# A change to a kernel

A Trainium2 kernel in Tile. Each change is traced through the code before it is run; then its result is given, and at the end why.

## The inputs

The reference program's inputs, by name, type and shape:

~~~text
x: float32 [4, 512, 64, 64]
L0_conv_w_qkv: float32 [192, 512]
L0_conv_w_out: float32 [512, 64]
L0_conv_scale: float32 [1]
L1_conv_router_w: float32 [8, 512]
L1_conv_router_b: float32 [8]
L1_conv_w1: float32 [8, 128, 512, 1, 1]
L1_conv_w2: float32 [8, 128, 128, 3, 3]
L1_conv_w3: float32 [8, 512, 128, 1, 1]
L1_conv_g1: float32 [128]
L1_conv_b1: float32 [128]
L1_conv_m1: float32 [128]
L1_conv_v1: float32 [128]
L1_conv_g2: float32 [128]
L1_conv_b2: float32 [128]
L1_conv_m2: float32 [128]
L1_conv_v2: float32 [128]
L1_conv_g3: float32 [512]
L1_conv_b3: float32 [512]
L1_conv_m3: float32 [512]
L1_conv_v3: float32 [512]
L2_conv_Wq: float32 [64, 512]
L2_conv_bq: float32 [64]
L2_conv_Wk: float32 [64, 512]
L2_conv_bk: float32 [64]
L2_conv_Wv: float32 [512, 512]
L2_conv_bv: float32 [512]
L2_conv_gamma: float32 [1]
L3_conv_w_proj: float32 [1024, 512]
L3_conv_b_proj: float32 [1024]
L3_conv_discount: float32 [512]
L3_conv_gamma: float32 [1]
~~~

## The kernel

This version passes the check below. Parts that the changes do not touch are left out, as marked.

~~~python
from contextlib import ExitStack
import concourse.bass as bass
import concourse.tile as tile
from concourse import mybir
from concourse.masks import make_identity
from concourse._compat import with_exitstack
F32 = mybir.dt.float32
AF = mybir.ActivationFunctionType
ALU = mybir.AluOpType
AX = mybir.AxisListType
PSUM = bass.MemoryType.PSUM
B, C, H, W = 4, 512, 64, 64
P = 128
HW = H * W
NB = 512
NBLK = HW // NB
ROWS = NB // W
KC = C // P
D = 64
NT = HW // P
TPB = NB // P
NPAIR = NBLK // 2
E = 8
NPIECE = KC + 9 + KC
PW = W + 2
BIG = (H + 2) * PW
G1, B1, M1, V1, G2, B2, M2, V2 = range(8)
G3, B3, M3, V3 = 8, 12, 16, 20
BQK, BPROJ, DISC, RB, SCALE, GAM2, GAM3 = 24, 25, 33, 37, 45, 46, 47
BQ2, BK2 = 48, 49
NPRM = 50
SUM_LO, SUM_HI = 1e-26, 1e30
@with_exitstack
def unshifted(ctx: ExitStack, tc: tile.TileContext, fits, x, wqkv_t, wout_t, router_t,
                experts, wqk_t, wv_t, bv, wproj_t, prm, out):
    nc = tc.nc
    const = ctx.enter_context(tc.tile_pool(name="const", bufs=1))
    xpool = ctx.enter_context(tc.tile_pool(name="xpool", bufs=5))
    bigp = ctx.enter_context(tc.tile_pool(name="bigp", bufs=3))
    fourp = ctx.enter_context(tc.tile_pool(name="fourp", bufs=6))
    blkp = ctx.enter_context(tc.tile_pool(name="blkp", bufs=7))
    small = ctx.enter_context(tc.tile_pool(name="small", bufs=2))
    ps = ctx.enter_context(tc.tile_pool(name="ps", bufs=2, space=PSUM))
    def pair_psum(name):
        return ps.tile([P, 2, NB], F32, tag="s", name=name, bufs=3)
    def bank(name, shape=(P, NB)):
        return ps.tile(list(shape), F32, tag="acc", name=name)
    def four(name):
        return fourp.tile([P, 2, NB], F32, tag="four", name=name)
    def block(name, shape=(P, NB)):
        return blkp.tile(list(shape), F32, tag="blk", name=name)
    def flat(t):
        return t.rearrange("p h n -> p (h n)")
    def load_x(b):
        tiles = []
        for pr in range(NPAIR):
            t = xpool.tile([P, KC, 2 * NB], F32, tag="x", name=f"x_{b}_{pr}")
            nc.sync.dma_start(t, x[b, :, pr * 2 * NB:(pr + 1) * 2 * NB].rearrange("(kc p) n -> p kc n", p=P))
            tiles.append(t)
        return tiles
    wqkv_sb = const.tile([P, KC, 3 * D], F32, tag="wqkv", name="wqkv_sb")
    nc.sync.dma_start(wqkv_sb, wqkv_t.rearrange("(kc p) o -> p kc o", p=P))
    xs = load_x(0)
    prm_sb = const.tile([P, NPRM], F32, tag="prm", name="prm_sb")
    nc.sync.dma_start(prm_sb, prm)
    wout_sb = const.tile([P, C], F32, tag="wout", name="wout_sb")
    for h in range(2):
        nc.sync.dma_start(wout_sb[h * D:(h + 1) * D, :], wout_t)
    router_sb = const.tile([P, KC, E], F32, tag="router", name="router_sb")
    nc.sync.dma_start(router_sb, router_t.rearrange("(kc p) e -> p kc e", p=P))
    wqk_sb = const.tile([P, KC, 2 * D], F32, tag="wqk", name="wqk_sb")
    nc.sync.dma_start(wqk_sb, wqk_t.rearrange("(kc p) o -> p kc o", p=P))
    wv_sb = const.tile([P, KC, C], F32, tag="wv", name="wv_sb")
    nc.sync.dma_start(wv_sb, wv_t.rearrange("(kc p) o -> p kc o", p=P))
    bv_sb = const.tile([P, C], F32, tag="bv", name="bv_sb")
    nc.sync.dma_start(bv_sb, bv.to_broadcast([P, C]))
    wproj_sb = const.tile([P, KC, 2 * C], F32, tag="wproj", name="wproj_sb")
    nc.sync.dma_start(wproj_sb, wproj_t.rearrange("(kc p) o -> p kc o", p=P))
    def col(i, n=1):
        return prm_sb[:, i:i + n]
    ident = const.tile([P, P], F32, tag="ident", name="ident")
    make_identity(nc, ident)
    ones = const.tile([P, P], F32, tag="ones", name="ones")
    nc.gpsimd.memset(ones, 1.0)
    fold = const.tile([P, P], F32, tag="fold", name="fold")
    for h in range(2):
        nc.vector.tensor_tensor(fold[:, h * D:(h + 1) * D], ident[:, 0:D], ident[:, D:P], ALU.add)
    kbd = const.tile([P, P], F32, tag="kbd", name="kbd")
    nc.gpsimd.memset(kbd, 0.0)
    bn_s = const.tile([P, 6], F32, tag="bn_s", name="bn_s")
    bn_t = const.tile([P, 6], F32, tag="bn_t", name="bn_t")
    bn_v = const.tile([P, 6], F32, tag="bn_v", name="bn_v")
    groups = [(0, 1, G1, B1, M1, V1), (1, 1, G2, B2, M2, V2), (2, KC, G3, B3, M3, V3)]
    for j, n, _, _, _, v in groups:
        nc.vector.tensor_scalar(bn_v[:, j:j + n], col(v, n), 1e-5, None, ALU.add)
    nc.scalar.activation(bn_s, bn_v, AF.Sqrt)
    nc.vector.reciprocal(bn_v, bn_s)
    for j, n, g, be, m, _ in groups:
        nc.vector.tensor_tensor(bn_s[:, j:j + n], bn_v[:, j:j + n], col(g, n), ALU.mult)
        nc.vector.tensor_tensor(bn_v[:, j:j + n], bn_s[:, j:j + n], col(m, n), ALU.mult)
        nc.vector.tensor_tensor(bn_t[:, j:j + n], col(be, n), bn_v[:, j:j + n], ALU.subtract)
    stat = const.tile([P, 2, B * NPAIR], F32, tag="stat", name="stat")
    def layer0(b, xs):
        key = bigp.tile([P, HW], F32, tag="big", name=f"key_{b}")
        qv = bigp.tile([P, 2, NPAIR * NB], F32, tag="big", name=f"qv_{b}")
        qry = qv[:, 0, :]
        vt = qv[:, 1, :].rearrange("p (t d) -> p t d", d=D)
        ring4 = bigp.tile([P, 4, 2, NB], F32, tag="big", name=f"ring_{b}")
        ring = [ring4[:, i] for i in range(4)]
        ring += [fourp.tile([P, 2, NB], F32, tag="four", name=f"ring_{b}_{i}") for i in (4, 5)]
        pool_acc = small.tile([P, KC, NPAIR], F32, tag="pool_acc", name=f"pool_{b}")
        def project_in(y, col0, pr):
            for kc in range(KC):
                for h in range(2):
                    nc.tensor.matmul(y[h * D:(h + 1) * D, :], wqkv_sb[:, kc, col0:col0 + D],
                                     xs[pr][:, kc, h * NB:(h + 1) * NB], start=kc == 0, stop=kc == KC - 1)
        def v_transpose(pr, vv, vsb):
            tr = vv[:, 1, :].rearrange("p (j c) -> p j c", c=P)
            for j in range(TPB):
                nc.tensor.transpose(tr[:, j, :], vsb[:, j * P:(j + 1) * P], ident)
            t0 = pr * 2 * TPB
            nc.vector.tensor_copy(
                vt[:, t0:t0 + 2 * TPB, :].rearrange("p (h j) d -> p j h d", h=2),
                tr.rearrange("p j (h d) -> p j h d", h=2))
        pend = None
        for pr in range(NPAIR):
            kq = pair_psum(f"kq_{b}_{pr}")
            project_in(kq[:, 0, :], 0, pr)
            project_in(kq[:, 1, :], D, pr)
            for h in range(2):
                n0 = (2 * pr + h) * NB
                for to in range(2):
                    nc.scalar.copy(key[to * D:(to + 1) * D, n0:n0 + NB], kq[h * D:(h + 1) * D, 0, :])
            nc.vector.tensor_copy(qry[:, pr * NB:(pr + 1) * NB], kq[:, 1, :])
            vv = pair_psum(f"vv_{b}_{pr}")
            project_in(vv[:, 0, :], 2 * D, pr)
            vsb = block(f"vsb_{b}_{pr}")
            nc.vector.tensor_copy(vsb, vv[:, 0, :])
            if pend is not None:
                v_transpose(*pend)
            pend = (pr, vv, vsb)
        accs, avs = {}, {}
        def scores(i):
            pr, kt = divmod(i, NT)
            s = pair_psum(f"s_{b}_{i}")
            for h in range(2):
                r = slice(h * D, (h + 1) * D)
                nc.tensor.matmul(s[:, h, :], key[r, kt * P:(kt + 1) * P],
                                 qry[r, pr * NB:(pr + 1) * NB], start=True, stop=True)
            p = ring[i % 6]
            nc.scalar.activation(p, s, AF.Exp)
            if kt == 1:
                accs[pr] = four(f"acc_{b}_{pr}")
                nc.vector.tensor_tensor(accs[pr], ring[(i - 1) % 6], p, ALU.add)
            elif kt > 1:
                nc.vector.tensor_tensor(accs[pr], accs[pr], p, ALU.add)
        def values(i):
            pr, kt = divmod(i, NT)
            if kt == 0:
                avs[pr] = bank(f"av_{b}_{pr}")
            for h in range(2):
                nc.tensor.matmul(avs[pr][h * D:(h + 1) * D, :], vt[:, kt, :], ring[i % 6][:, h, :],
                                 start=kt == 0, stop=kt == NT - 1)
            return project(pr) if kt == NT - 1 else []
        def project(pr):
            av, acc = avs[pr], accs[pr]
            den = bank(f"den_{b}_{pr}")
            for h in range(2):
                nc.tensor.matmul(den[h * D:(h + 1) * D, :], ones[:, 0:D], acc[:, h, :],
                                 start=True, stop=True)
            av_sb = block(f"avsb_{b}_{pr}")
            nc.scalar.copy(av_sb, av)
            rec = block(f"rec_{b}_{pr}")
            nc.vector.reciprocal(rec, den)
            o = block(f"o_{b}_{pr}")
            nc.vector.tensor_tensor(o, av_sb, rec, ALU.mult)
            i = b * NPAIR + pr
            nc.vector.tensor_reduce(stat[:, 0, i:i + 1], rec, AX.X, ALU.max)
            nc.vector.tensor_reduce(stat[:, 1, i:i + 1], rec, AX.X, ALU.min)
            def out_step(m):
                y = pair_psum(f"y_{b}_{pr}_{m}")
                for h in range(2):
                    r = slice(h * D, (h + 1) * D)
                    nc.tensor.matmul(y[:, h, :], wout_sb[r, m * P:(m + 1) * P], o[r, :],
                                     start=True, stop=True)
                nc.vector.scalar_tensor_tensor(xs[pr][:, m, :], flat(y), col(SCALE), xs[pr][:, m, :],
                                               ALU.mult, ALU.add, accum_out=pool_acc[:, m, pr:pr + 1])
            return [lambda m=m: out_step(m) for m in range(KC)]
        groups = [range(i, min(i + 3, NPAIR * NT)) for i in range(0, NPAIR * NT, 3)]
        late = []
        for g in range(len(groups) + 1):
            if g < len(groups):
                for i in groups[g]:
                    scores(i)
                if g == 0:
                    v_transpose(*pend)
                if late and groups[g][0] % NT >= 6:
                    late.pop(0)()
            if g:
                for i in groups[g - 1]:
                    late += values(i)
        for step in late:
            step()
        return pool_acc
    def layer1(b, xs, pool_acc):
        pooled = small.tile([P, KC], F32, tag="pooled", name=f"pooled_{b}")
        nc.vector.tensor_reduce(pooled, pool_acc, AX.X, ALU.add)
        nc.vector.tensor_scalar(pooled, pooled, 1.0 / HW, None, ALU.mult)
        prod = small.tile([P, KC, E], F32, tag="prod", name=f"prod_{b}")
        logit = bank(f"logit_{b}", (P, E))
        for kc in range(KC):
            nc.vector.tensor_scalar(prod[:, kc, :], router_sb[:, kc, :], pooled[:, kc:kc + 1], None, ALU.mult)
            nc.tensor.matmul(logit, ones, prod[:, kc, :], start=kc == 0, stop=kc == KC - 1)
        rw = small.tile([P, E], F32, tag="rw", name=f"rw_{b}")
        nc.vector.tensor_tensor(rw, logit, col(RB, E), ALU.add)
        nc.scalar.activation(rw, rw, AF.Sigmoid)
        wcq = bigp.tile([P, NPIECE + 4 * NPAIR, P], F32, tag="big", name=f"wc_{b}")
        wc = wcq[:, 0:NPIECE, :]
        qs = wcq[:, NPIECE:, :].rearrange("p (a j) c -> p a (j c)", a=NPAIR)
        for i, (j, n) in enumerate(((0, 4), (4, 3), (7, 3), (10, 3), (13, 4))):
            pool, tag = ((xpool, "x"), (bigp, "big"))[i % 2]
            ex = pool.tile([P, 4, E, P], F32, tag=tag, name=f"ex_{b}_{j}")
            nc.sync.dma_start(ex[:, 0:n], experts[j:j + n].rearrange("n p e c -> p n e c"))
            acc = wc[:, j:j + n, :]
            nc.vector.tensor_scalar(acc, ex[:, 0:n, 0, :], rw[:, 0:1], None, ALU.mult)
            for e in range(1, E):
                nc.vector.scalar_tensor_tensor(acc, ex[:, 0:n, e, :], rw[:, e:e + 1], acc,
                                               ALU.mult, ALU.add)
        h1 = bigp.tile([P, H + 2, PW], F32, tag="big", name=f"h1_{b}")
        nc.gpsimd.memset(h1[:, 0, :], 0.0)
        nc.gpsimd.memset(h1[:, H + 1, :], 0.0)
        nc.gpsimd.memset(h1[:, 1:H + 1, 0:1], 0.0)
        nc.gpsimd.memset(h1[:, 1:H + 1, PW - 1:PW], 0.0)
        for pr in range(NPAIR):
            y = pair_psum(f"c1_{b}_{pr}")
            for h in range(2):
                for kc in range(KC):
                    nc.tensor.matmul(y[:, h, :], wc[:, kc, :], xs[pr][:, kc, h * NB:(h + 1) * NB],
                                     start=kc == 0, stop=kc == KC - 1)
            r0 = 1 + 2 * pr * ROWS
            nc.scalar.activation(h1[:, r0:r0 + 2 * ROWS, 1:1 + W],
                                 y.rearrange("p h (r w) -> p (h r) w", w=W), AF.Relu,
                                 bias=bn_t[:, 0:1], scale=bn_s[:, 0:1])
        def conv2(pr):
            y = pair_psum(f"c2_{b}_{pr}")
            for h in range(2):
                r0 = (2 * pr + h) * ROWS
                for t in range(9):
                    dy, dx = divmod(t, 3)
                    nc.tensor.matmul(y[:, h, :].rearrange("p (r w) -> p r w", w=W), wc[:, KC + t, :],
                                     h1[:, r0 + dy:r0 + ROWS + dy, dx:dx + W],
                                     start=t == 0, stop=t == 8)
            h2 = four(f"h2_{b}_{pr}")
            nc.scalar.activation(h2, y, AF.Relu, bias=bn_t[:, 1:2], scale=bn_s[:, 1:2])
            return h2
        def conv3(pr, h2):
            for m in range(KC):
                y = pair_psum(f"c3_{b}_{pr}_{m}")
                for h in range(2):
                    nc.tensor.matmul(y[:, h, :], wc[:, KC + 9 + m, :], h2[:, h, :], start=True, stop=True)
                xm = xs[pr][:, m, :]
                nc.vector.scalar_tensor_tensor(xm, flat(y), bn_s[:, 2 + m:3 + m], xm, ALU.mult, ALU.add)
                nc.scalar.activation(xm, xm, AF.Relu, bias=bn_t[:, 2 + m:3 + m])
        return conv2, conv3, qs
    def layer2(b, xs, conv2, conv3, qs):
        ks = small.tile([P, NPAIR], F32, tag="ks", name=f"ks_{b}")
        g = bank(f"g_{b}", (P, C))
        sp = bigp.tile([P, 4, 2, NB], F32, tag="big", name=f"sp_{b}")
        kts = {}
        def features(w, pair):
            z = pair_psum(f"z_{b}_{w}_{pair[0]}")
            for i, pr in enumerate(pair):
                for kc in range(KC):
                    for h in range(2):
                        nc.tensor.matmul(z[h * D:(h + 1) * D, i, :], wqk_sb[:, kc, w * D:(w + 1) * D],
                                         xs[pr][:, kc, h * NB:(h + 1) * NB], start=kc == 0, stop=kc == KC - 1)
            i = 2 * (len(kts) // 2 % 2)
            e, u = sp[:, i], sp[:, i + 1]
            pos, ln = four(f"pos_{b}_{w}_{pair[0]}"), four(f"ln_{b}_{w}_{pair[0]}")
            nc.scalar.activation(e, z, AF.Abs, bias=col(BQ2 + w))
            nc.scalar.activation(pos, z, AF.Relu, bias=col(BQ2 + w))
            nc.scalar.activation(e, e, AF.Exp, scale=-1.0)
            nc.vector.tensor_scalar(u, e, 1.0, None, ALU.add)
            nc.scalar.activation(ln, u, AF.Ln)
            nc.vector.scalar_tensor_tensor(u, u, -1.0, e, ALU.add, ALU.subtract)
            nc.vector.tensor_tensor(pos, pos, ln, ALU.add)
            for i, pr in enumerate(pair):
                if w:
                    k = block(f"k_{b}_{pr}")
                    nc.vector.scalar_tensor_tensor(k, pos[:, i, :], 1.0, u[:, i, :], ALU.mult, ALU.subtract,
                                                   accum_out=ks[:, pr:pr + 1])
                    kts[w, pr] = k
                else:
                    nc.vector.tensor_tensor(qs[:, pr, :], pos[:, i, :], u[:, i, :], ALU.subtract)
                    kts[w, pr] = None
        def key_transpose(pr):
            k = kts[1, pr]
            ktr = bank(f"ktr_{b}_{pr}", (P, TPB, P))
            for j in range(TPB):
                nc.tensor.transpose(ktr[:, j, :], k[:, j * P:(j + 1) * P], ident)
            kt = block(f"kt_{b}_{pr}", (P, TPB, P))
            nc.scalar.copy(kt, ktr)
            kts[pr] = kt
        moved = []
        def move(pr, j):
            xtr = pair_psum(f"xtr_{b}_{pr}_{j}")
            for h in range(2):
                n0 = h * NB + j * P
                for kc in range(KC):
                    nc.tensor.transpose(xtr[:, h, kc * P:(kc + 1) * P], xs[pr][:, kc, n0:n0 + P], ident)
            xt = four(f"xt_{b}_{pr}_{j}")
            (nc.scalar.copy if j % 2 else nc.vector.tensor_copy)(xt, xtr)
            moved.append(xt)
        def products(pr, between=()):
            between = list(between)
            for j in range(TPB):
                t = pr * TPB + j
                if j + 2 < TPB:
                    move(pr, j + 2)
                elif between:
                    between.pop(0)()
                xt = moved.pop(0)
                for h in range(2):
                    nc.tensor.matmul(g[h * D:(h + 1) * D, :], kts[pr][:, j, h * D:(h + 1) * D], xt[:, h, :],
                                     start=t == 0, stop=t == NPAIR * TPB - 1)
        def ahead(pr):
            return [lambda j=j: move(pr, j) for j in range(2)]
        h2 = {0: conv2(0), 1: conv2(1)}
        conv3(0, h2[0])
# ... lines 330 to 347 left out
        products(2, ahead(3))
        kfold = bank(f"kfold_{b}", (P, NPAIR))
        nc.tensor.matmul(kfold, fold, ks, start=True, stop=True)
        ksum = small.tile([P, 1], F32, tag="ksum", name=f"ksum_{b}")
        nc.vector.tensor_reduce(ksum, kfold, AX.X, ALU.add)
        for h in range(2):
            r = slice(h * D, (h + 1) * D)
            nc.vector.tensor_scalar(kbd[r, r], ones[r, 0:D], ksum[r, :], 1e-6, ALU.mult, ALU.add)
        def normed(pr):
            den = bank(f"den2_{b}_{pr}")
            nc.tensor.matmul(den, kbd, qs[:, pr, :], start=True, stop=True)
            nrm = block(f"nrm_{b}_{pr}")
            nc.vector.reciprocal(nrm, den)
            nc.vector.tensor_tensor(qs[:, pr, :], qs[:, pr, :], nrm, ALU.mult)
        products(3, [lambda: normed(0)])
        g_sb = block(f"gsb_{b}", (P, C))
        nc.scalar.copy(g_sb, g)
        gk = pair_psum(f"gk_{b}")
        for kc in range(KC):
            nc.tensor.matmul(gk[:, 0, kc * P:(kc + 1) * P], g_sb[:, kc * P:(kc + 1) * P], fold,
                             start=True, stop=True)
        gt = block(f"gt_{b}", (P, KC, P))
        nc.scalar.copy(gt, gk[:, 0, :].rearrange("p (kc c) -> p kc c", c=P))
        normed(1)
        kvp = gk[:, 1, :]
        for kc in range(KC):
            nc.tensor.matmul(kvp, gt[:, kc, :], wv_sb[:, kc, :], start=kc == 0, stop=kc == KC - 1)
        kv = small.tile([P, C], F32, tag="kv", name=f"kv_{b}", bufs=1)
        nc.vector.scalar_tensor_tensor(kv, bv_sb, ksum, kvp, ALU.mult, ALU.add)
        nc.vector.tensor_scalar(kv, kv, col(GAM2), None, ALU.mult)
        def add_values(pr):
            for m in range(KC):
                y = pair_psum(f"wv_{b}_{pr}_{m}")
                for h in range(2):
                    r = slice(h * D, (h + 1) * D)
                    nc.tensor.matmul(y[:, h, :], kv[r, m * P:(m + 1) * P], qs[r, pr, :],
                                     start=True, stop=True)
                xm = xs[pr][:, m, :]
                if m < KC - 1:
                    nc.vector.tensor_tensor(xm, flat(y), xm, ALU.add)
                else:
                    t = flat(four(f"wvt_{b}_{pr}"))
                    nc.scalar.copy(t, flat(y))
                    nc.gpsimd.tensor_tensor(xm, xm, t, ALU.add)
        return normed, add_values
    def layer3(b, xs, normed, add_values):
        def scanned(m):
            s = bigp.tile([P, HW], F32, tag="big", name=f"rows_{b}_{m}")
            t = bigp.tile([P, W, H], F32, tag="big", name=f"cols_{b}_{m}")
            disc = flat(four(f"disc_{b}_{m}"))
            nc.scalar.activation(disc, ones[:, 0:1].to_broadcast([P, 2 * NB]), AF.Copy, scale=col(DISC + m))
            nc.gpsimd.memset(disc.rearrange("p (r w) -> p r w", w=W)[:, :, 0:1], 0.0)
            for pr in range(NPAIR):
                if m == 0:
                    add_values(pr)
                    if pr + 2 < NPAIR:
                        normed(pr + 2)
                blk = slice(pr * 2 * NB, (pr + 1) * 2 * NB)
                y = pair_psum(f"ps_{b}_{m}_{pr}")
                for h in range(2):
                    for kc in range(KC):
                        nc.tensor.matmul(y[:, h, :], wproj_sb[:, kc, C + m * P:C + (m + 1) * P],
                                         xs[pr][:, kc, h * NB:(h + 1) * NB], start=kc == 0, stop=kc == KC - 1)
                nc.scalar.activation(s[:, blk], flat(y), AF.Identity, bias=col(BPROJ + KC + m))
                nc.vector.tensor_tensor_scan(s[:, blk], disc, s[:, blk], 0.0, ALU.mult, ALU.add)
                rows = s[:, blk].rearrange("p (h w) -> p w h", w=W)
                r0 = pr * 2 * ROWS
                nc.scalar.copy(t[:, :, r0:r0 + 2 * ROWS], rows)
            tf = t.rearrange("p w h -> p (w h)")
            for c in range(NPAIR):
                blk = slice(c * 2 * NB, (c + 1) * 2 * NB)
                nc.vector.tensor_tensor_scan(tf[:, blk], disc, tf[:, blk], 0.0, ALU.mult, ALU.add)
                c0 = c * 2 * ROWS
                nc.scalar.activation(s.rearrange("p (h w) -> p w h", w=W)[:, c0:c0 + 2 * ROWS, :],
                                     t[:, c0:c0 + 2 * ROWS, :], AF.Sigmoid)
            return s
        def gated(m, s):
            for pr in range(NPAIR):
                blk = slice(pr * 2 * NB, (pr + 1) * 2 * NB)
                y = pair_psum(f"pg_{b}_{m}_{pr}")
                for h in range(2):
                    for kc in range(KC):
                        nc.tensor.matmul(y[:, h, :], wproj_sb[:, kc, m * P:(m + 1) * P],
                                         xs[pr][:, kc, h * NB:(h + 1) * NB], start=kc == 0, stop=kc == KC - 1)
                nc.vector.scalar_tensor_tensor(s[:, blk], flat(y), col(BPROJ + m), s[:, blk], ALU.add, ALU.mult)
                nc.vector.scalar_tensor_tensor(s[:, blk], s[:, blk], col(GAM3), xs[pr][:, m, :],
                                               ALU.mult, ALU.add)
                nc.sync.dma_start(out[b, m * P:(m + 1) * P, blk], s[:, blk])
        sf = scanned(0)
        for m in range(KC):
            nxt = scanned(m + 1) if m + 1 < KC else None
            gated(m, sf)
            sf = nxt
    with tc.manual_schedule(engines={mybir.EngineType.PE}):
        for b in range(B):
            pool_acc = layer0(b, xs)
            convs = layer1(b, xs, pool_acc)
            nxt = load_x(b + 1) if b + 1 < B else None
            tail = layer2(b, xs, *convs)
            layer3(b, xs, *tail)
            xs = nxt
    ends = small.tile([P, 2], F32, tag="ends", name="ends", bufs=1)
    nc.vector.tensor_reduce(ends[:, 0:1], stat[:, 0, :], AX.X, ALU.max)
    nc.vector.tensor_reduce(ends[:, 1:2], stat[:, 1, :], AX.X, ALU.min)
    fit = small.tile([P, 2], F32, tag="fit", name="fit", bufs=1)
    nc.vector.tensor_scalar(fit[:, 0:1], ends[:, 0:1], 1.0 / SUM_LO, None, ALU.is_le)
    nc.vector.tensor_scalar(fit[:, 1:2], ends[:, 1:2], 1.0 / SUM_HI, None, ALU.is_ge)
    nc.vector.tensor_tensor(fit[:, 0:1], fit[:, 0:1], fit[:, 1:2], ALU.mult)
    cnt = bank("cnt", (1, 2))
    nc.tensor.matmul(cnt, fit[:, 0:1], ones[:, 0:2], start=True, stop=True)
    nc.vector.tensor_copy(fits, cnt)
@with_exitstack
def general(ctx: ExitStack, tc: tile.TileContext, x, wqkv_t, wout_t, router_t,
                experts, wqk_t, wv_t, bv, wproj_t, prm, out):
    nc = tc.nc
    const = ctx.enter_context(tc.tile_pool(name="g_const", bufs=1))
    xpool = ctx.enter_context(tc.tile_pool(name="g_xpool", bufs=5))
    bigp = ctx.enter_context(tc.tile_pool(name="g_bigp", bufs=3))
    expp = ctx.enter_context(tc.tile_pool(name="g_expp", bufs=2))
    blkp = ctx.enter_context(tc.tile_pool(name="g_blkp", bufs=2))
    small = ctx.enter_context(tc.tile_pool(name="g_small", bufs=2))
    ps = ctx.enter_context(tc.tile_pool(name="g_ps", bufs=2, space=PSUM))
    flip = [0]
    def mm_psum(name):
        flip[0] ^= 1
        return ps.tile([P, NB], F32, tag="a" if flip[0] else "b", name=name)
    def load_x(b):
        tiles = []
        for kc in range(KC):
            t = xpool.tile([P, HW], F32, tag="x", name=f"x_{b}_{kc}")
            nc.sync.dma_start(t, x[b, kc * P:(kc + 1) * P, :])
            tiles.append(t)
        return tiles
    wqkv_sb = const.tile([P, KC, 3 * D], F32, tag="wqkv", name="wqkv_sb")
    nc.scalar.dma_start(wqkv_sb, wqkv_t.rearrange("(kc p) o -> p kc o", p=P))
    xs = load_x(0)
    prm_sb = const.tile([P, NPRM], F32, tag="prm", name="prm_sb")
    nc.scalar.dma_start(prm_sb, prm)
    wout_sb = const.tile([D, C], F32, tag="wout", name="wout_sb")
    nc.scalar.dma_start(wout_sb, wout_t)
    router_sb = const.tile([P, KC, E], F32, tag="router", name="router_sb")
    nc.scalar.dma_start(router_sb, router_t.rearrange("(kc p) e -> p kc e", p=P))
    wqk_sb = const.tile([P, KC, 2 * D], F32, tag="wqk", name="wqk_sb")
    nc.scalar.dma_start(wqk_sb, wqk_t.rearrange("(kc p) o -> p kc o", p=P))
    wv_sb = const.tile([P, KC, C], F32, tag="wv", name="wv_sb")
    nc.scalar.dma_start(wv_sb, wv_t.rearrange("(kc p) o -> p kc o", p=P))
    bv_sb = const.tile([D, C], F32, tag="bv", name="bv_sb")
    nc.scalar.dma_start(bv_sb, bv.to_broadcast([D, C]))
    wproj_sb = const.tile([P, KC, 2 * C], F32, tag="wproj", name="wproj_sb")
    nc.scalar.dma_start(wproj_sb, wproj_t.rearrange("(kc p) o -> p kc o", p=P))
    def col(i, n=1):
        return prm_sb[:, i:i + n]
    ident = const.tile([P, P], F32, tag="ident", name="ident")
    make_identity(nc, ident)
    ones = const.tile([P, P], F32, tag="ones", name="ones")
    nc.gpsimd.memset(ones, 1.0)
    bn_s = const.tile([P, 6], F32, tag="bn_s", name="bn_s")
    bn_t = const.tile([P, 6], F32, tag="bn_t", name="bn_t")
    bn_v = const.tile([P, 6], F32, tag="bn_v", name="bn_v")
    groups = [(0, 1, G1, B1, M1, V1), (1, 1, G2, B2, M2, V2), (2, KC, G3, B3, M3, V3)]
    for j, n, _, _, _, v in groups:
        nc.vector.tensor_scalar(bn_v[:, j:j + n], col(v, n), 1e-5, None, ALU.add)
    nc.scalar.activation(bn_s, bn_v, AF.Sqrt)
    nc.vector.reciprocal(bn_v, bn_s)
    for j, n, g, be, m, _ in groups:
        nc.vector.tensor_tensor(bn_s[:, j:j + n], bn_v[:, j:j + n], col(g, n), ALU.mult)
        nc.vector.tensor_tensor(bn_v[:, j:j + n], bn_s[:, j:j + n], col(m, n), ALU.mult)
        nc.vector.tensor_tensor(bn_t[:, j:j + n], col(be, n), bn_v[:, j:j + n], ALU.subtract)
    inner = const.tile([P, ROWS, W], F32, tag="inner", name="inner")
    nc.gpsimd.memset(inner, 1.0)
    nc.gpsimd.memset(inner[:, :, 0:1], 0.0)
    def layer0(b, xs):
        key = bigp.tile([D + 1, HW], F32, tag="big", name=f"key_{b}")
        qry = bigp.tile([D + 1, HW], F32, tag="big", name=f"qry_{b}")
        vt = bigp.tile([P, NT, P], F32, tag="big", name=f"vt_{b}")
        nc.gpsimd.memset(key[D:D + 1, :], 1.0)
        nc.gpsimd.memset(vt[:, :, D:P], 1.0)
        pool_acc = small.tile([P, KC, NBLK], F32, tag="pool_acc", name=f"pool_{b}")
        def v_transpose(nb, vsb):
            tr = ps.tile([P, TPB, D], F32, tag="tr", name=f"vtr_{b}_{nb}")
            for j in range(TPB):
                nc.tensor.transpose(tr[:, j, :], vsb[:, j * P:(j + 1) * P], ident[:D, :D])
            nc.vector.tensor_copy(vt[:, nb * TPB:(nb + 1) * TPB, 0:D], tr)
        pend = None
        for nb in range(NBLK):
            blk = slice(nb * NB, (nb + 1) * NB)
            kq = ps.tile([P, NB], F32, tag="a", name=f"kq_{b}_{nb}")
            for kc in range(KC):
                nc.tensor.matmul(kq, wqkv_sb[:, kc, 0:P], xs[kc][:, blk], start=kc == 0, stop=kc == KC - 1)
            vp = ps.tile([D, NB], F32, tag="b", name=f"vp_{b}_{nb}")
            for kc in range(KC):
                nc.tensor.matmul(vp, wqkv_sb[:, kc, P:3 * D], xs[kc][:, blk], start=kc == 0, stop=kc == KC - 1)
            nc.scalar.copy(key[0:D, blk], kq[0:D, :])
            nc.vector.tensor_copy(qry[0:D, blk], kq[D:P, :])
            vsb = blkp.tile([D, NB], F32, tag="t0", name=f"vsb_{b}_{nb}")
            nc.scalar.copy(vsb, vp)
            if pend is not None:
                v_transpose(*pend)
            pend = (nb, vsb)
        v_transpose(*pend)
        def max_step(qb, mx, i):
            qt, kb = divmod(i, NBLK)
            s = ps.tile([P, NB], F32, tag="b", name=f"s1_{b}_{qb}_{i}")
            q0 = qb * NB + qt * P
            nc.tensor.matmul(s, qry[0:D, q0:q0 + P], key[0:D, kb * NB:(kb + 1) * NB], start=True, stop=True)
            nc.vector.tensor_reduce(mx[:, qt, kb:kb + 1], s, AX.X, ALU.max)
        def max_end(qb, mx):
            neg = small.tile([P, TPB], F32, tag="neg", name=f"neg_{b}_{qb}")
            nc.vector.tensor_reduce(neg, mx, AX.X, ALU.max, negate=True)
            tr = ps.tile([1, NB], F32, tag="tr", name=f"mtr_{b}_{qb}")
            for j in range(TPB):
                nc.tensor.transpose(tr[:, j * P:(j + 1) * P], neg[:, j:j + 1], ident)
            nc.vector.tensor_copy(qry[D:D + 1, qb * NB:(qb + 1) * NB], tr)
        def project(qb, av):
            blk = slice(qb * NB, (qb + 1) * NB)
            rec = blkp.tile([D, NB], F32, tag="t1", name=f"rec_{b}_{qb}")
            nc.vector.reciprocal(rec, av[D:P, :])
            o = blkp.tile([D, NB], F32, tag="t0", name=f"o_{b}_{qb}")
            nc.vector.tensor_tensor(o, av[0:D, :], rec, ALU.mult)
            def finish():
                for m in range(KC):
                    y = ps.tile([P, NB], F32, tag="tr", name=f"y_{b}_{qb}_{m}")
                    nc.tensor.matmul(y, wout_sb[:, m * P:(m + 1) * P], o, start=True, stop=True)
                    nc.vector.scalar_tensor_tensor(
                        xs[m][:, blk], y, col(SCALE), xs[m][:, blk], ALU.mult, ALU.add,
                        accum_out=pool_acc[:, m, qb:qb + 1])
            return finish
        def new_mx(qb):
            return small.tile([P, TPB, NBLK], F32, tag="mx", name=f"mx_{b}_{qb}")
        mx = new_mx(0)
        for i in range(NT):
            max_step(0, mx, i)
        max_end(0, mx)
        finish = None
        for qb in range(NBLK):
            blk = slice(qb * NB, (qb + 1) * NB)
            av = ps.tile([P, NB], F32, tag="acc", name=f"av_{b}_{qb}")
            more = qb + 1 < NBLK
            if more:
                mx = new_mx(qb + 1)
            last = None
            for kt in range(NT):
                s = ps.tile([P, NB], F32, tag="a", name=f"s2_{b}_{qb}_{kt}")
                nc.tensor.matmul(s, key[:, kt * P:(kt + 1) * P], qry[:, blk], start=True, stop=True)
                p = blkp.tile([P, NB], F32, tag="p", name=f"p_{b}_{qb}_{kt}", bufs=3)
# ... lines 593 to 608 left out
    def layer1(b, xs, pool_acc):
        pooled = small.tile([P, KC], F32, tag="pooled", name=f"pooled_{b}")
        nc.vector.tensor_reduce(pooled, pool_acc, AX.X, ALU.add)
        nc.vector.tensor_scalar(pooled, pooled, 1.0 / HW, None, ALU.mult)
        prod = small.tile([P, KC, E], F32, tag="prod", name=f"prod_{b}")
        logit = ps.tile([P, E], F32, tag="tr", name=f"logit_{b}")
        for kc in range(KC):
            nc.vector.tensor_scalar(prod[:, kc, :], router_sb[:, kc, :], pooled[:, kc:kc + 1], None, ALU.mult)
            nc.tensor.matmul(logit, ones, prod[:, kc, :], start=kc == 0, stop=kc == KC - 1)
        rw = small.tile([P, E], F32, tag="rw", name=f"rw_{b}")
        nc.vector.tensor_tensor(rw, logit, col(RB, E), ALU.add)
        nc.scalar.activation(rw, rw, AF.Sigmoid)
        wc = bigp.tile([P, NPIECE, P], F32, tag="big", name=f"wc_{b}")
        for j in range(NPIECE):
            ex = expp.tile([P, E, P], F32, tag="ex", name=f"ex_{b}_{j}")
            nc.sync.dma_start(ex, experts[j])
            nc.vector.tensor_scalar(wc[:, j, :], ex[:, 0, :], rw[:, 0:1], None, ALU.mult)
            for e in range(1, E):
                nc.vector.scalar_tensor_tensor(wc[:, j, :], ex[:, e, :], rw[:, e:e + 1], wc[:, j, :],
                                               ALU.mult, ALU.add)
        h1 = bigp.tile([P, H + 2, PW], F32, tag="big", name=f"h1_{b}")
        nc.gpsimd.memset(h1[:, 0, :], 0.0)
        nc.gpsimd.memset(h1[:, H + 1, :], 0.0)
        nc.gpsimd.memset(h1[:, 1:H + 1, 0:1], 0.0)
        nc.gpsimd.memset(h1[:, 1:H + 1, PW - 1:PW], 0.0)
        h2 = bigp.tile([P, HW], F32, tag="big", name=f"h2_{b}")
        for nb in range(NBLK):
            blk = slice(nb * NB, (nb + 1) * NB)
            y = mm_psum(f"c1_{b}_{nb}")
            for kc in range(KC):
                nc.tensor.matmul(y, wc[:, kc, :], xs[kc][:, blk], start=kc == 0, stop=kc == KC - 1)
            nc.scalar.activation(h1[:, 1 + nb * ROWS:1 + (nb + 1) * ROWS, 1:1 + W],
                                 y.rearrange("p (r w) -> p r w", w=W), AF.Relu,
                                 bias=bn_t[:, 0:1], scale=bn_s[:, 0:1])
        for nb in range(NBLK):
            y = mm_psum(f"c2_{b}_{nb}")
            for t in range(9):
                dy, dx = divmod(t, 3)
                nc.tensor.matmul(y.rearrange("p (r w) -> p r w", w=W), wc[:, KC + t, :],
                                 h1[:, nb * ROWS + dy:(nb + 1) * ROWS + dy, dx:dx + W],
                                 start=t == 0, stop=t == 8)
            nc.scalar.activation(h2[:, nb * NB:(nb + 1) * NB], y, AF.Relu,
                                 bias=bn_t[:, 1:2], scale=bn_s[:, 1:2])
        for nb in range(NBLK):
            blk = slice(nb * NB, (nb + 1) * NB)
            for m in range(KC):
                y = mm_psum(f"c3_{b}_{nb}_{m}")
                nc.tensor.matmul(y, wc[:, KC + 9 + m, :], h2[:, blk], start=True, stop=True)
                nc.vector.scalar_tensor_tensor(xs[m][:, blk], y, bn_s[:, 2 + m:3 + m], xs[m][:, blk],
                                               ALU.mult, ALU.add)
                nc.scalar.activation(xs[m][:, blk], xs[m][:, blk], AF.Relu, bias=bn_t[:, 2 + m:3 + m])
    def layer2(b, xs):
        qk = bigp.tile([P, HW], F32, tag="big", name=f"qk_{b}")
        ks8 = small.tile([P, NBLK], F32, tag="ks8", name=f"ks8_{b}")
        g = ps.tile([D, C], F32, tag="acc", name=f"g_{b}")
        def features(nb):
# ... lines 665 to 668 left out
            pos = blkp.tile([P, NB], F32, tag="t0", name=f"pos_{b}_{nb}")
            nc.vector.tensor_scalar(pos, z, col(BQK), 0.0, ALU.add, ALU.max)
            e = blkp.tile([P, NB], F32, tag="p", name=f"e_{b}_{nb}", bufs=3)
            nc.scalar.activation(e, z, AF.Abs, bias=col(BQK))
            nc.scalar.activation(e, e, AF.Exp, scale=-1.0)
            u = blkp.tile([P, NB], F32, tag="t1", name=f"u_{b}_{nb}")
            nc.vector.tensor_scalar(u, e, 1.0, None, ALU.add)
            d = blkp.tile([P, NB], F32, tag="t2", name=f"d_{b}_{nb}")
            nc.vector.tensor_scalar(d, u, -1.0, 2.0 ** -23, ALU.add, ALU.max)
            nc.vector.reciprocal(d, d)
            ln = blkp.tile([P, NB], F32, tag="t3", name=f"ln_{b}_{nb}")
# ... lines 680 to 685 left out
        def products(nb):
            ktr = ps.tile([P, TPB, D], F32, tag="tr", name=f"ktr_{b}_{nb}")
# ... lines 688 to 690 left out
            kt = blkp.tile([P, TPB, D], F32, tag="kt", name=f"kt_{b}_{nb}")
            nc.scalar.copy(kt, ktr)
            def move(j):
                n0 = nb * NB + j * P
                xtr = mm_psum(f"xtr_{b}_{nb}_{j}")
                for kc in range(KC):
                    nc.tensor.transpose(xtr[:, kc * P:(kc + 1) * P], xs[kc][:, n0:n0 + P], ident)
                xt = blkp.tile([P, C], F32, tag="xt", name=f"xt_{b}_{nb}_{j}")
                (nc.scalar.copy if j % 2 else nc.vector.tensor_copy)(xt, xtr)
                return xt
# ... lines 701 to 711 left out
        ksk = small.tile([P, 1], F32, tag="ksk", name=f"ksk_{b}")
        nc.vector.tensor_reduce(ksk, ks8, AX.X, ALU.add)
        ksum = small.tile([D, 1], F32, tag="ksum", name=f"ksum_{b}")
        nc.vector.tensor_copy(ksum, ksk[D:P, :])
        kbc = small.tile([D, P], F32, tag="kbc", name=f"kbc_{b}", bufs=1)
        nc.vector.tensor_scalar(kbc, ones[0:D, :], ksum, 1e-6, ALU.mult, ALU.add)
        g_sb = blkp.tile([D, C], F32, tag="t0", name=f"gsb_{b}")
        nc.scalar.copy(g_sb, g)
        gtr = ps.tile([P, KC, D], F32, tag="tr", name=f"gtr_{b}")
        for kc in range(KC):
            nc.tensor.transpose(gtr[:, kc, :], g_sb[:, kc * P:(kc + 1) * P], ident[:D, :D])
        gt = blkp.tile([P, KC, D], F32, tag="kt", name=f"gt_{b}")
        nc.vector.tensor_copy(gt, gtr)
        kvp = ps.tile([D, C], F32, tag="acc", name=f"kvp_{b}")
        for kc in range(KC):
            nc.tensor.matmul(kvp, gt[:, kc, :], wv_sb[:, kc, :], start=kc == 0, stop=kc == KC - 1)
        kv = blkp.tile([D, C], F32, tag="kv", name=f"kv_{b}", bufs=1)
        nc.vector.scalar_tensor_tensor(kv, bv_sb, ksum, kvp, ALU.mult, ALU.add)
        nc.vector.tensor_scalar(kv, kv, prm_sb[0:D, GAM2:GAM2 + 1], None, ALU.mult)
        for nb in range(NBLK):
            blk = slice(nb * NB, (nb + 1) * NB)
            den = ps.tile([P, NB], F32, tag="tr", name=f"den_{b}_{nb}")
            nc.tensor.matmul(den, kbc, qk[0:D, blk], start=True, stop=True)
            nrm = blkp.tile([P, NB], F32, tag="t1", name=f"nrm_{b}_{nb}")
            nc.vector.reciprocal(nrm, den)
            for m in range(KC):
                y = mm_psum(f"wv_{b}_{nb}_{m}")
                nc.tensor.matmul(y, kv[:, m * P:(m + 1) * P], qk[0:D, blk], start=True, stop=True)
                t = blkp.tile([P, NB], F32, tag="t2", name=f"wvt_{b}_{nb}_{m}")
                nc.vector.tensor_tensor(t, y, nrm, ALU.mult)
                nc.gpsimd.tensor_tensor(xs[m][:, blk], xs[m][:, blk], t, ALU.add)
    def layer3(b, xs):
        def scanned(m):
            t = bigp.tile([P, W, H], F32, tag="big", name=f"cols_{b}_{m}")
            tf = t.rearrange("p w h -> p (w h)")
            tv = t.rearrange("p w h -> p h w")
            s = bigp.tile([P, H, W], F32, tag="big", name=f"rows_{b}_{m}")
            sf = s.rearrange("p h w -> p (h w)")
            for nb in range(NBLK):
                blk = slice(nb * NB, (nb + 1) * NB)
                y = mm_psum(f"ps_{b}_{m}_{nb}")
                for kc in range(KC):
                    nc.tensor.matmul(y, wproj_sb[:, kc, C + m * P:C + (m + 1) * P], xs[kc][:, blk],
                                     start=kc == 0, stop=kc == KC - 1)
                nc.scalar.activation(tv[:, nb * ROWS:(nb + 1) * ROWS, :],
                                     y.rearrange("p (h w) -> p h w", w=W), AF.Identity,
                                     bias=col(BPROJ + KC + m))
            disc = blkp.tile([P, NB], F32, tag="t0", name=f"disc_{b}_{m}")
            nc.vector.tensor_scalar(disc, inner.rearrange("p r w -> p (r w)"), col(DISC + m), None, ALU.mult)
            for nb in range(NBLK):
                blk = slice(nb * NB, (nb + 1) * NB)
                nc.vector.tensor_tensor_scan(tf[:, blk], disc, tf[:, blk], 0.0, ALU.mult, ALU.add)
            for nb in range(NBLK):
                blk = slice(nb * NB, (nb + 1) * NB)
                nc.gpsimd.tensor_copy(s[:, nb * ROWS:(nb + 1) * ROWS, :], tv[:, nb * ROWS:(nb + 1) * ROWS, :])
                nc.vector.tensor_tensor_scan(sf[:, blk], disc, sf[:, blk], 0.0, ALU.mult, ALU.add)
                nc.scalar.activation(sf[:, blk], sf[:, blk], AF.Sigmoid)
            return sf
        def gated(m, sf):
            for nb in range(NBLK):
                blk = slice(nb * NB, (nb + 1) * NB)
                y = mm_psum(f"pg_{b}_{m}_{nb}")
                for kc in range(KC):
                    nc.tensor.matmul(y, wproj_sb[:, kc, m * P:(m + 1) * P], xs[kc][:, blk],
                                     start=kc == 0, stop=kc == KC - 1)
                nc.vector.scalar_tensor_tensor(sf[:, blk], y, col(BPROJ + m), sf[:, blk], ALU.add, ALU.mult)
                nc.vector.scalar_tensor_tensor(sf[:, blk], sf[:, blk], col(GAM3), xs[m][:, blk],
                                               ALU.mult, ALU.add)
            nc.gpsimd.dma_start(out[b, m * P:(m + 1) * P, :], sf)
        sf = scanned(0)
        for m in range(KC):
            nxt = scanned(m + 1) if m + 1 < KC else None
            gated(m, sf)
            sf = nxt
    for b in range(B):
        pool_acc = layer0(b, xs)
# ... lines 788 to 791 left out
        xs = nxt
@with_exitstack
def tile_kernel(ctx: ExitStack, tc: tile.TileContext, *args):
    nc = tc.nc
    flagp = ctx.enter_context(tc.tile_pool(name="flagp", bufs=1))
    fits = flagp.tile([1, 2], mybir.dt.int32, tag="fits", name="fits")
    unshifted(tc, fits, *args)
    n = nc.values_load(fits[0:1, 0:1], min_val=0, max_val=P)
    with tc.If(n < P):
        general(tc, *args)
def kernel(**inputs):
# ... lines 803 to 806 left out
    def rows(v):
        return v.reshape(-1, P).T
    def spread(v):
        return np.broadcast_to(v.reshape(1, -1), (P, v.size))
# ... lines 811 to 834 left out
    args = [nc.dram_tensor(k, v.shape, mybir.dt.from_np(v.dtype), kind="ExternalInput").ap()
            for k, v in arrays.items()]
    args.append(nc.dram_tensor("out_dram", (B, C, HW), F32, kind="ExternalOutput").ap())
# ... lines 838 to 842 left out
~~~

## The check

Each version is built for the chip and then run in the instruction-level simulator with its race detector on. The run must end, and the outputs must be finite and agree with the reference within bounds. A version can fail by a data race, a semaphore race, a deadlock, NaN or inf, wrong values, a read of memory that it has not written, or a refusal by the build. The simulator fills memory that was never written with NaN and refuses most reads of bytes that still belong to an earlier tile. Tile gives a tile its slot at its first write; tiles of one tag take their slots in the order in which the code first writes them, while other ready work may be reordered; a deadlock over slots is found when the kernel is built.

## Change 1, to the kernel above

~~~diff
--- before.py
+++ after.py
@@ -99,6 +99,16 @@
         nc.vector.tensor_tensor(bn_s[:, j:j + n], bn_v[:, j:j + n], col(g, n), ALU.mult)
         nc.vector.tensor_tensor(bn_v[:, j:j + n], bn_s[:, j:j + n], col(m, n), ALU.mult)
         nc.vector.tensor_tensor(bn_t[:, j:j + n], col(be, n), bn_v[:, j:j + n], ALU.subtract)
+    wr_sb = const.tile([P, E], F32, tag="wr", name="wr_sb")
+    wo_t = pair_psum("wo_t")
+    wot_sb = block("wot_sb")
+    for kc in range(KC):
+        nc.tensor.transpose(wo_t[:, 0, kc * P:(kc + 1) * P], wout_sb[:, kc * P:(kc + 1) * P], ident)
+    nc.vector.tensor_copy(wot_sb, wo_t[:, 0, :])
+    for kc in range(KC):
+        nc.tensor.matmul(wo_t[:, 1, 0:E], wot_sb[:, kc * P:(kc + 1) * P], router_sb[:, kc, :],
+                         start=kc == 0, stop=kc == KC - 1)
+    nc.vector.tensor_scalar(wr_sb, wo_t[:, 1, 0:E], col(SCALE), 1.0 / HW, ALU.mult, ALU.mult)
     stat = const.tile([P, 2, B * NPAIR], F32, tag="stat", name="stat")
     def layer0(b, xs):
         key = bigp.tile([P, HW], F32, tag="big", name=f"key_{b}")
@@ -173,7 +183,11 @@
             rec = block(f"rec_{b}_{pr}")
             nc.vector.reciprocal(rec, den)
             o = block(f"o_{b}_{pr}")
-            nc.vector.tensor_tensor(o, av_sb, rec, ALU.mult)
+            last = pr == NPAIR - 1
+            if last:
+                nc.vector.scalar_tensor_tensor(o, av_sb, 1.0, rec, ALU.mult, ALU.mult, accum_out=osum)
+            else:
+                nc.vector.tensor_tensor(o, av_sb, rec, ALU.mult)
             i = b * NPAIR + pr
             nc.vector.tensor_reduce(stat[:, 0, i:i + 1], rec, AX.X, ALU.max)
             nc.vector.tensor_reduce(stat[:, 1, i:i + 1], rec, AX.X, ALU.min)
@@ -184,8 +198,14 @@
                     nc.tensor.matmul(y[:, h, :], wout_sb[r, m * P:(m + 1) * P], o[r, :],
                                      start=True, stop=True)
                 nc.vector.scalar_tensor_tensor(xs[pr][:, m, :], flat(y), col(SCALE), xs[pr][:, m, :],
-                                               ALU.mult, ALU.add, accum_out=pool_acc[:, m, pr:pr + 1])
+                                               ALU.mult, ALU.add,
+                                               accum_out=None if last else pool_acc[:, m, pr:pr + 1])
             return [lambda m=m: out_step(m) for m in range(KC)]
+        osum = small.tile([P, 1], F32, tag="osum", name=f"osum_{b}")
+        junk = four(f"junk_{b}")
+        for kc in range(KC):
+            nc.scalar.activation(flat(junk), xs[NPAIR - 1][:, kc, :], AF.Copy,
+                                 accum_out=pool_acc[:, kc, NPAIR - 1:NPAIR])
         groups = [range(i, min(i + 3, NPAIR * NT)) for i in range(0, NPAIR * NT, 3)]
         late = []
         for g in range(len(groups) + 1):
@@ -194,31 +214,50 @@
                     scores(i)
                 if g == 0:
                     v_transpose(*pend)
-                if late and groups[g][0] % NT >= 6:
+                hold = 2 if groups[g][0] >= NT * (NPAIR - 1) else 0
+                if len(late) > hold and groups[g][0] % NT >= 6:
                     late.pop(0)()
             if g:
                 for i in groups[g - 1]:
                     late += values(i)
+            if g == len(groups) - 2:
+                pooled = small.tile([P, KC], F32, tag="pooled", name=f"pooled_{b}")
+                nc.vector.tensor_reduce(pooled, pool_acc, AX.X, ALU.add)
+                nc.vector.tensor_scalar(pooled, pooled, 1.0 / HW, None, ALU.mult)
+                base = small.tile([P, E], F32, tag="base", name=f"base_{b}")
+                nc.vector.tensor_scalar(base, router_sb[:, 0, :], pooled[:, 0:1], None, ALU.mult)
+                for kc in range(1, KC):
+                    nc.vector.scalar_tensor_tensor(base, router_sb[:, kc, :], pooled[:, kc:kc + 1], base,
+                                                   ALU.mult, ALU.add)
+        return base, osum, late
+    def layer1(b, xs, base, osum, late):
+        for _ in range(4):
+            late.pop(0)()
+        prod = small.tile([P, E], F32, tag="prod", name=f"prod_{b}")
+        nc.vector.scalar_tensor_tensor(prod, wr_sb, osum, base, ALU.mult, ALU.add)
+        logit = bank(f"logit_{b}", (P, E))
+        nc.tensor.matmul(logit, ones, prod, start=True, stop=True)
+        rw = small.tile([P, E], F32, tag="rw", name=f"rw_{b}")
+        nc.vector.tensor_tensor(rw, logit, col(RB, E), ALU.add)
+        nc.scalar.activation(rw, rw, AF.Exp, scale=-1.0)
+        nc.vector.tensor_scalar(rw, rw, 1.0, None, ALU.add)
+        nc.vector.reciprocal(rw, rw)
         for step in late:
             step()
-        return pool_acc
-    def layer1(b, xs, pool_acc):
-        pooled = small.tile([P, KC], F32, tag="pooled", name=f"pooled_{b}")
-        nc.vector.tensor_reduce(pooled, pool_acc, AX.X, ALU.add)
-        nc.vector.tensor_scalar(pooled, pooled, 1.0 / HW, None, ALU.mult)
-        prod = small.tile([P, KC, E], F32, tag="prod", name=f"prod_{b}")
-        logit = bank(f"logit_{b}", (P, E))
-        for kc in range(KC):
-            nc.vector.tensor_scalar(prod[:, kc, :], router_sb[:, kc, :], pooled[:, kc:kc + 1], None, ALU.mult)
-            nc.tensor.matmul(logit, ones, prod[:, kc, :], start=kc == 0, stop=kc == KC - 1)
-        rw = small.tile([P, E], F32, tag="rw", name=f"rw_{b}")
-        nc.vector.tensor_tensor(rw, logit, col(RB, E), ALU.add)
-        nc.scalar.activation(rw, rw, AF.Sigmoid)
         wcq = bigp.tile([P, NPIECE + 4 * NPAIR, P], F32, tag="big", name=f"wc_{b}")
         wc = wcq[:, 0:NPIECE, :]
         qs = wcq[:, NPIECE:, :].rearrange("p (a j) c -> p a (j c)", a=NPAIR)
-        for i, (j, n) in enumerate(((0, 4), (4, 3), (7, 3), (10, 3), (13, 4))):
-            pool, tag = ((xpool, "x"), (bigp, "big"))[i % 2]
+        diag = four(f"diag_{b}").rearrange("p h (e c) -> p (h e) c", c=P)
+        for e in range(E):
+            nc.vector.tensor_scalar(diag[:, e, :], ident, rw[:, e:e + 1], None, ALU.mult)
+        ex = xpool.tile([P, KC, E, P], F32, tag="x", name=f"ex_{b}_0")
+        nc.sync.dma_start(ex, experts[0:KC].rearrange("n p e c -> p n e c"))
+        mix = bank(f"mix_{b}", (P, KC, P))
+        for e in range(E):
+            nc.tensor.matmul(mix, diag[:, e, :], ex[:, :, e, :], start=e == 0, stop=e == E - 1)
+        nc.scalar.copy(wc[:, 0:KC, :], mix)
+        for i, (j, n) in enumerate(((4, 3), (7, 3), (10, 3), (13, 4))):
+            pool, tag = ((bigp, "big"), (xpool, "x"))[i % 2]
             ex = pool.tile([P, 4, E, P], F32, tag=tag, name=f"ex_{b}_{j}")
             nc.sync.dma_start(ex[:, 0:n], experts[j:j + n].rearrange("n p e c -> p n e c"))
             acc = wc[:, j:j + n, :]
@@ -440,8 +479,8 @@
             sf = nxt
     with tc.manual_schedule(engines={mybir.EngineType.PE}):
         for b in range(B):
-            pool_acc = layer0(b, xs)
-            convs = layer1(b, xs, pool_acc)
+            base, osum, late = layer0(b, xs)
+            convs = layer1(b, xs, base, osum, late)
             nxt = load_x(b + 1) if b + 1 < B else None
             tail = layer2(b, xs, *convs)
             layer3(b, xs, *tail)
~~~

### Trace

1. The hunks in the diff's order.
 - Prologue: new `wr_sb` (const, [128, 8]), `wo_t` (a `ps` tag "s" pair, two banks) and `wot_sb` (tag "blk"); four transposes, one copy, four matmuls, one `tensor_scalar`.
 - `project`: for `pr == 3` the product `o` also gives `accum_out=osum`.
 - `out_step`: for `pr == 3` there is no `accum_out`. `pr` 0 to 2 still write `pool_acc[:, m, pr:pr + 1]`.
 - New `osum` (small) and `junk` (tag "four"). Four ScalarE copies of `xs[3]` write `pool_acc[:, kc, 3:4]`.
 - Group loop: `hold` limits the pops of `late`. At `g == len(groups) - 2`, `pooled` and `base` are computed.
 - `layer1`: four pops, `prod`, `logit`, a sigmoid built from Exp, then the remaining `late` steps.
 - Pieces 0 to 3 are mixed on TensorE through `diag` (tag "four"), `ex` (tag "x") and `mix` (tag "acc"). The other four transfers alternate big, x, big, x.
 - Driver: passes `base, osum, late`.

2. Is `wr_sb` right? `wout_sb` row h*64+d holds `wout_t[d, :]`. Transposing a 128-column chunk gives [c, p] in `wo_t[:, 0, ...]`, four chunks of 128 fp32 filling one 2 KiB bank. `wot_sb` copies it before the matmuls read it. Those contract c against `router_sb[:, kc, :]` and give [p, e] in the other bank, with `start` only at kc 0. `col(SCALE)` is one column used for all four m in the old code, and now multiplies rows indexed by p. That is the same value only if the column is uniform. The host fill lies in the partly omitted `kernel`, where a `spread` helper appears; the filling line is not printed, so the point stays open without carrying weight.

3. Does PSUM space hold? Tag "s" is 3 pairs, or 6 banks, and "acc" is 2 banks, making 8. The new tiles reuse these tags, and `mix` is 4 * 128 * 4 = 2048 bytes, one bank. One matmul with 512 output columns satisfies the bank limit in the Trainium skill's PSUM page.

4. Is the algebra of the last pair right? The sum of updated x over pair 3 is the sum of old x plus SCALE times wout applied to the sum of o. The four copies read `xs[3]` before any pair-3 `out_step` writes it in program order, and tracked write-after-read dependencies keep that. `osum` is written in `project(3)` at g = 43 and read in `layer1`, later in the code. The `ones` matmul sums both halves h over 128 partitions. This part closes, provided `pooled` sees complete sums for pairs 0, 1 and 2.

5. Who writes each column of `pool_acc` before `tensor_reduce(pooled, pool_acc, ...)`? There are 128 score steps and so 43 groups, g running 0 to 43. The reduction is at g = 41.
 - Column 3 is written by the four ScalarE copies before the loop.
 - Pair 0: score 31 lies in group 10 (30, 31, 32), whose values run at g = 11. Remainders at g = 11, 12, 13 are 1, 4, 7, so pops come at g = 13 to 16, all four with `hold` 0.
 - Pair 1: score 63 is in group 21, whose values run at g = 22. Remainders at 22, 23, 24 are 2, 5, 8, so pops come at g = 24 to 27, all four.
 - Pair 2: score 95 is in group 31 (93, 94, 95), whose values run at g = 32. At g = 33 the start is 99, remainder 3, so nothing pops. At g = 34 the start is 102, remainder 6.

6. What does `hold` do to pair 2? `hold = 2 if groups[g][0] >= NT * (NPAIR - 1) else 0` tests 102 >= 96, giving 2. At g = 34 `len(late)` is 4 > 2, so m = 0 runs. At g = 35 it is 3 > 2, so m = 1 runs. From g = 36 to 42 it is 2 > 2, false. So at g = 41 the steps m = 2 and m = 3 of pair 2 are still in the list.

7. Does another line write those columns? `pool_acc[:, 2, 2]` and `pool_acc[:, 3, 2]` have only one writer, the `accum_out` of the pair-2 `out_step` for that m. No memset touches `pool_acc`, and the ScalarE copies name column 3 only. The held steps run first in `layer1`: `late` then has 2 + 4 = 6 entries, and `for _ in range(4)` pops pair 2 m = 2, 3 and pair 3 m = 0, 1. That is after the reduction in the code, so dependency tracking makes them writers after the read. Scheduling cannot turn them round.

8. What does the reduction then read? `tensor_reduce(pooled, pool_acc, AX.X, ALU.add)` takes the whole [128, 4, 4] tile, so two of sixteen columns per partition were never written in this tile. In batch 0 the tile is the first of its tag and its slot is fresh, so those bytes are the NaN fill. `pooled[:, 2]` and `pooled[:, 3]` would be NaN, then `base`, `logit` and `rw`, and every mixed weight. The held steps come too late to mend `base`.

9. Remaining places, briefly. `junk` gets its slot at its write, before ring tiles 4 and 5 are written; with the accumulators that stays within 6 "four" slots. The held closures keep only `o_2` in "blk", one of 7 slots. `ex_{b}_0` takes the fifth "x" slot. The next x piece waits for it, and its readers are the mix matmuls, which need `rw`, not a later tile. In "big", `wc` and the two `ex` tiles fit 3 slots once layer 0's three are dead, and `h1` waits on readers that finish. `mix` follows `logit` in "acc", with `av` and `den` already read. `diag` sums `rw[e] * ex` through the identity, matching the old mix. No GpSimd operand is in PSUM. These close.

10. Weighing: the space, algebra and slot questions close. The read of two `pool_acc` columns before their only writers is certain on every schedule and comes in batch 0, before any output. The simulator should meet it at the `pooled` reduction, as a read of never-written bytes. A NaN report is the same fault. The forecast is an uninitialised read, with NaN as the nearest alternative label.

Verdict before the run: it reads memory that it has not written, or goes out of bounds (chance of passing: 3 in 100).

### Result

The version read memory that it had not written, or went out of bounds.

~~~text
RuntimeError: Attempt to read data for sbuf tensor pool_0_155 (id: 34) accessed memory that's partially uninitialized
~~~

## Trying a fix

Steps 6 to 8 found it: `pool_0_155` is batch 0's `pool_acc`, partly unwritten because `hold` keeps pair 2's m = 2 and 3 past g = 41. The repair runs both held steps, then the reduction, at g = 43; `layer1` pops the other two.

~~~diff
--- before.py
+++ after.py
@@ -221,5 +221,7 @@
                 for i in groups[g - 1]:
                     late += values(i)
-            if g == len(groups) - 2:
+            if g == len(groups):
+                for _ in range(2):
+                    late.pop(0)()
                 pooled = small.tile([P, KC], F32, tag="pooled", name=f"pooled_{b}")
                 nc.vector.tensor_reduce(pooled, pool_acc, AX.X, ALU.add)
@@ -232,5 +234,5 @@
         return base, osum, late
     def layer1(b, xs, base, osum, late):
-        for _ in range(4):
+        for _ in range(2):
             late.pop(0)()
         prod = small.tile([P, E], F32, tag="prod", name=f"prod_{b}")
~~~

At g = 43 `late` holds six entries, pair 2's two first, so all sixteen columns of `pool_acc` have their writers before the reduction. TensorE keeps its order and no tile is added. Pair 3 still enters through `osum`, not twice. What remains is a fault that the NaN fill hid, such as a scale column that is not uniform, or a slot deadlock; the build got past the latter already. Chance of passing: 90 in 100.

The patched version passed the check.

The pass confirms that filling all sixteen columns before the reduction cures the fault; the patched version was not run on a chip. It gives up part of the change: `pooled` and `base` no longer come at g = 41, ahead of the last values, but wait for both held steps at g = 43. The hold itself stays. A `hold` of 0 is another place where the code would allow a repair; no run tried it.

## Why change 1 failed

The deciding rule is the check's: a read such as this `tensor_reduce`'s needs an earlier write of every byte it names, and the message reports its breach. The missing writes follow from the code.

In the original kernel, `for step in late: step()` finished every step in `layer0` before `layer1` reduced `pool_acc`.

A chip would be harmed too: the code lets leftover bytes enter the router sums, and the later writes cannot mend `base`.

The trace in hindsight. Steps 5 to 8 decided it, and they hold. Step 2 left open whether `SCALE` is uniform, since the host fill is left out. The patched version keeps the same `wr_sb` and agrees with the reference, which supports the folding for the tested inputs. Its pass also speaks, in the simulator, for the slot, bank and `mix` answers of steps 3 and 9: the patch adds no tile and leaves those lines as they were.

To carry over. When a change delays queued steps and moves a reduction ahead of the final drain, list each column the reduction reads and count the loop trip on which its only writer is popped. A hold limit that leaves entries in the queue must leave none that the reduction needs, unless they are popped before it.
